# Stacked graph neural network layers with edge-wise attention and segment sums

A Trainium2 kernel in raw Bass, and a series of changes to it. Each change is traced through the code, then its result is given.

The kernel runs several graph layers, each with dense phases over 49 node tiles and an edge pass over 440 visits, where a visit pairs 512 edges with one block of 128 destination nodes. In an edge pass the sync queue loads indices and features into rings, the gpsimd queue gathers source rows, and the tensor engine forms squared distances, spreads per-node values to edges, and reduces edge values into PSUM. The scalar engine turns squares into one-hot matrices and takes exponentials, while the vector engine computes logits, running maxima, weighted values and the sums per block. The tensor, scalar and vector engines each run a software-pipelined body, in which `after`, `now`, `before`, `earlier` and `oldest` stand for visits i + 1 down to i - 3. Counting semaphores, mostly one increment per visit, order the engines and guard buffer slots and PSUM banks.

## The inputs

The reference program's inputs, by name, type and shape:

~~~text
x: float32 [6250, 128]
src: int32 [200000]
dst: int32 [200000]
edge_type_8: int32 [200000]
node_type_4: int32 [6250]
L0_gnn_W_k: float32 [4, 128, 128]
L0_gnn_W_q: float32 [4, 128, 128]
L0_gnn_W_v: float32 [4, 128, 128]
L0_gnn_W_pre: float32 [4, 128, 128]
L0_gnn_W_a: float32 [4, 128, 128]
L0_gnn_rel_att: float32 [4, 8, 32, 32]
L0_gnn_rel_msg: float32 [4, 8, 32, 32]
L0_gnn_rel_pri: float32 [4, 8]
L0_gnn_skip: float32 [4]
L1_gnn_ln1_g: float32 [128]
L1_gnn_ln1_b: float32 [128]
L1_gnn_W: float32 [128, 128]
L1_gnn_att_src: float32 [4, 32]
L1_gnn_att_dst: float32 [4, 32]
L1_gnn_gat_b: float32 [128]
L1_gnn_ln2_g: float32 [128]
L1_gnn_ln2_b: float32 [128]
L1_gnn_w1: float32 [128, 256]
L1_gnn_b1: float32 [256]
L1_gnn_w2: float32 [256, 128]
L1_gnn_b2: float32 [128]
L2_gnn_weight: float32 [128, 128]
L2_gnn_bias: float32 [128]
L3_gnn_Wq: float32 [128, 128]
L3_gnn_Wk: float32 [128, 128]
L3_gnn_Wv: float32 [128, 128]
L3_gnn_Wo: float32 [128, 128]
L3_gnn_bo: float32 [128]
L3_gnn_W1: float32 [256, 128]
L3_gnn_b1: float32 [256]
L3_gnn_W2: float32 [128, 256]
L3_gnn_b2: float32 [128]
L3_gnn_bn1_w: float32 [128]
L3_gnn_bn1_b: float32 [128]
L3_gnn_bn2_w: float32 [128]
L3_gnn_bn2_b: float32 [128]
~~~

## The kernel

This version passes the check below. Parts that the changes do not touch are left out, as marked.

~~~python
from contextlib import ExitStack, contextmanager
import numpy as np
import concourse.bass as bass
from concourse import mybir
ALU = mybir.AluOpType
ACT = mybir.ActivationFunctionType
AX = mybir.AxisListType
F32 = mybir.dt.float32
BF16 = mybir.dt.bfloat16
I32 = mybir.dt.int32
P = 128
N = 6250
NT = -(-N // P)
NP = NT * P
TAIL = N - (NT - 1) * P
E = 200000
G = 4
GE = G * P
NG = -(-E // GE)
NV = -(-(NG + NT - 1) // G) * G
VC = 4
VP = NV // VC
D = 128
R = 8
T = 4
BIG = 2.0 ** 100
LN_EPS = 1e-5
LAM = 0.3
SLOPE = 0.2
def bcast(ap, shape):
    return ap.unsqueeze(len(ap.shape)).broadcast_to(shape)
class Phase:
    def __init__(self, nc, name, ctx):
        self.nc, self.name, self.ctx, self.sems = nc, name, ctx, []
    def sb(self, name, shape, dt=F32):
        return self.ctx.enter_context(self.nc.sbuf_tensor(f"{self.name}_{name}", shape, dt))
    def ps(self, name, shape, dt=F32):
        return self.ctx.enter_context(self.nc.psum_tensor(f"{self.name}_{name}", shape, dt))
    def sem(self, name):
        self.sems.append(self.nc.alloc_semaphore(f"{self.name}_{name}"))
        return self.sems[-1]
# ... lines 42 to 48 left out
class Chain:
    def __init__(self, eng, sem):
        self.eng, self.sem, self.n = eng, sem, 0
    def __call__(self, ins):
        self.n += 1
        ins.then_inc(self.sem, 1)
        self.eng.wait_ge(self.sem, self.n)
def node_tiles(eng, body):
# ... lines 57 to 62 left out
def known(t, least):
    return not isinstance(t, int) or t >= least
class LayerNorm:
# ... lines 66 to 70 left out
    def vector(self, nc, dve):
# ... lines 72 to 74 left out
        link(nc.vector.tensor_scalar(self.mean[:], self.mean[:], 1.0 / D, None, ALU.mult))
        nc.vector.tensor_tensor(self.out, self.x, bcast(self.mean[:], shape), ALU.subtract).then_inc(self.centred, 1)
        dve.wait_ge(self.squared, 1)
        link(nc.vector.reduce_sum(self.var[:], self.square, AX.X))
# ... lines 79 to 90 left out
    def scalar(self, nc, act):
# ... lines 92 to 94 left out
        nc.scalar.activation(self.var[:], self.var[:], ACT.Sqrt).then_inc(self.std_ready, 1)
def plan_visits(nc, c, edge, dram, res):
    with phase(nc, "plan") as p:
        ends_i, ends_b, ends_f = p.sb("ends_i", [1, 2, NG], I32), p.sb("ends_b", [1, 2, NG], I32), p.sb("ends_f", [1, 2, NG])
# ... lines 99 to 120 left out
        with nc.Block() as block:
            @block.sync
            def _(sp):
                sp.dma_start(ends_i[:], edge["ends"].rearrange("(o k) g -> o k g", o=1)).then_inc(loaded, 16)
                sp.dma_start(vis[:], c["visit_ids"]).then_inc(loaded, 16)
                sp.dma_start(git[:], c["group_ids"][:, 0:NG].broadcast_to([P, NG])).then_inc(loaded, 16)
                sp.dma_start(his[:, 0:n_hist], edge["src"].rearrange("g e -> (g e)").rearrange("(p j) -> p j", p=P)).then_inc(loaded, 16)
                sp.wait_ge(plan_ready, 1)
                with nc.allow_non_contiguous_dma(reason="a few hundred block numbers, once"):
                    sp.dma_start(dram["blocks"].rearrange("(c p) -> p c", c=VC), bvi[:]).then_inc(idx_stored, 16)
                sp.wait_ge(idx_stored, 16)
                sp.dma_start(res["blocks"][:], dram["blocks"].rearrange("(o v) -> o v", o=1)).then_inc(block_row_in, 16)
                for k in range(VC):
                    sp.wait_ge(made, k + 1)
# ... lines 135 to 143 left out
            def _(pool):
                pool.wait_ge(plan_ready, 1)
                for k in range(VC):
                    for out, tab in ((dst_g, "dst"), (src_g, "src"), (et_g, "et")):
                        pool.indirect_dma_start(out[:, k, :], None, edge[tab],
                                                bass.IndirectOffsetOnAxis(ap=tvi[:, k:k + 1], axis=0)).then_inc(gathered[k], 16)
            @block.tensor
            def _(pe):
# ... lines 152 to 163 left out
            def _(dve):
# ... lines 165 to 193 left out
                def take(k):
                    dve.wait_ge(turned, k + 1)
                    vs = slice(k * VP, (k + 1) * VP)
                    for ps, out in zip(ps_t, cols):
                        ins = nc.vector.tensor_copy(out[:, vs, :], ps[:].rearrange("p g v -> p v g"))
                    ins.then_inc(taken, 1)
                for k in range(VC):
                    s = k % 2
# ... lines 202 to 221 left out
def edge_pass(nc, name, c, dram, res, table, idx, width, heads, dot, softmax, acc, q=None, hist=None):
# ... lines 223 to 226 left out
    RING = 8
    SLOTS = 4
    with phase(nc, name) as p:
# ... lines 230 to 243 left out
        ends_hi, ends_lo = p.sb("ends_hi", [P, G, 5], BF16), p.sb("ends_lo", [P, G, 5], BF16)
        top_hi, top_lo = p.sb("top_hi", [P, 4], BF16), p.sb("top_lo", [P, 4], BF16)
        absent = p.sb("absent", [P, 1])
        turns = p.sb("turns", [1, 2])
        top = p.sb("top", [P, 4])
        drop, fade = p.sb("drop", [P, 2, 4]), p.sb("fade", [P, 2, 4])
        wv = p.sb("wv", [P, 2, G, aw])
        lo_hot, hi_hot = p.sb("lo_hot", [P, 2, G, P], BF16), p.sb("hi_hot", [P, 2, G, NT], BF16)
        ps_pick, ps_pick_t = p.ps("ps_pick", [P, GE]), p.ps("ps_pick_t", [P, GE])
        ps_turn, ps_back = p.ps("ps_turn", [4, GE]), p.ps("ps_back", [P, 512])
        ps_ref = p.ps("ps_ref", [P, 512]) if softmax else None
        ps_top, ps_sum = p.ps("ps_top", [P, 512]), p.ps("ps_sum", [P, 512])
        ps_hist = p.ps("ps_hist", [P, 512]) if hist is not None else None
        ps_q = p.ps("ps_q", [P, GE]) if dot or not softmax else ps_top[:, 256:512]
        idx_in = [p.sem(f"idx_in{k}") for k in range(RING)]
        feat_in = [p.sem(f"feat_in{k}") for k in range(SLOTS)]
        seg_in = [p.sem(f"seg_in{k}") for k in range(SLOTS)]
        rows_in = [p.sem(f"rows_in{k}") for k in range(RING)]
        (squares_done, pick_done, pick_t_done, q_done, prod_done, logit_done, turn_done, run_done, back_done, marked_done,
         top_part, absent_done, top_done, drop_done, ref_done, gap_part, gap_done, weight_done, wv_done, fade_done,
         sum_done, faded, acc_done, one, hot_done, hist_done, top_kept, gate, ends_done, ends_high, top_high,
         top_split, pick_b_done, pick_tb_done, edge_logit, zeroed) = (p.sem(n) for n in (
            "squares_done", "pick_done", "pick_t_done", "q_done", "prod_done", "logit_done", "turn_done", "run_done",
# ... lines 267 to 269 left out
        def visits(eng, body, ahead):
            for i in range(-ahead, RING):
                body(i, i % RING, i // RING)
            with eng.Fori(1, NV // RING - 1) as it:
                for k in range(RING):
                    body(it * RING + k, k, it)
            for i in range(NV - RING, NV + 3):
                body(i, i % RING, i // RING)
        def at(i, k, it, d):
            if isinstance(i, int):
                if not 0 <= i + d < NV:
                    return None
                u, s, t = i + d, (i + d) % RING, (i + d) // RING
            else:
                u, s, t = i + d, (k + d) % RING, it + (k + d) // RING
            return u, s, t, s % SLOTS, t * (RING // SLOTS) + s // SLOTS
        def up_to(count):
            return min(count, NV) if isinstance(count, int) else count
        def block_of(eng, u):
            return eng.value_load(res["blocks"][0:1, bass.ds(u, 1)], min_val=0, max_val=NT - 1)
        wv4 = wv[:].rearrange("p s g (h w) -> p s g h w", w=hw) if weighted else None
        with nc.Block() as block:
            @block.sync
            def _(sp):
                def body(i, k, it):
                    if v := at(i, k, it, 0):
                        u, s, t, _, _ = v
                        if known(u, RING):
                            sp.wait_ge(rows_in[s], t * 64)
                        sp.dma_start(idx_r[:, s, :], idx[:, bass.ds(u, 1), :].rearrange("p v g -> p (v g)")).then_inc(idx_in[s], 16)
                    if (v := at(i, k, it, -3)) is None:
                        return
                    u, s, t, s4, t4 = v
                    if known(u, SLOTS):
                        sp.wait_ge(squares_done, u - (SLOTS - 1))
                    sp.dma_start(feat_r[:, s4, :], dram["feat"][bass.ds(u, 1)].rearrange("v f e -> (v f) e")).then_inc(feat_in[s4], 16)
                    if softmax:
                        if known(u, SLOTS):
                            sp.wait_ge(run_done, u - (SLOTS - 1))
                            sp.wait_ge(marked_done, u - (SLOTS - 1))
                        sp.dma_start(flag_r[:, s4, :], dram["flag"][bass.ds(u, 1), :].broadcast_to([4, GE])).then_inc(seg_in[s4], 16)
                        sp.dma_start(last_r[:, s4, :], dram["last"][:, bass.ds(u, 1), :].rearrange("p v g -> p (v g)")).then_inc(seg_in[s4], 16)
                visits(sp, body, 0)
            @block.gpsimd
            def _(pool):
                nc.gpsimd.memset(turns[:], 0.0).then_inc(one, 1)
                pool.wait_ge(one, 1)
                def body(i, k, it):
                    if (v := at(i, k, it, 0)) is None:
                        return
                    u, s, t, _, _ = v
                    pool.wait_ge(idx_in[s], t * 16 + 16)
                    if known(u, RING):
                        pool.wait_ge(wv_done if weighted else sum_done, u - (RING - 1))
                    if known(u, 1):
                        pool.wait_ge(gate, u)
                    nc.gpsimd.tensor_tensor(turns[:, 0:1], turns[:, 1:2], turns[:, 1:2], ALU.add).then_inc(gate, 1)
                    for g in range(G):
                        pool.indirect_dma_start(rows[:, s, g, :], None, table,
                                                bass.IndirectOffsetOnAxis(ap=idx_r[:, s, g:g + 1], axis=0)).then_inc(rows_in[s], 16)
                visits(pool, body, 0)
            @block.tensor
            def _(pe):
# ... lines 333 to 338 left out
                def squares(v):
                    u, s, t, s4, t4 = v
                    pe.wait_ge(feat_in[s4], t4 * 16 + 16)
                    if known(u, 1):
                        if weighted:
                            pe.wait_ge(pick_tb_done if softmax else pick_t_done, u)
                        pe.wait_ge(pick_done, u)
                    if weighted:
                        nc.tensor.matmul(ps_pick_t[:], c["col_feat"], feat_r[:, s4, :], start=True, stop=True)
                    for g in range(G):
                        mm = nc.tensor.matmul(ps_pick[:, g * P:(g + 1) * P], feat_r[:, s4, g * P:(g + 1) * P],
                                              c["col_feat"], start=True, stop=True)
                    mm.then_inc(squares_done, 1)
                def await_maxima(v):
                    u, s, t, s4, t4 = v
                    pe.wait_ge(run_done, u + 1)
                    if known(u, 1):
                        pe.wait_ge(marked_done, u)
                def turn_back(v):
                    u, s, t, s4, t4 = v
                    for g in range(G):
                        mm = nc.tensor.transpose(ps_back[:, g * 4:(g + 1) * 4], run[:, g * P:(g + 1) * P], c["ident"][0:4, 0:4])
                    mm.then_inc(back_done, 1)
                def spread_max(v):
                    u, s, t, s4, t4 = v
                    pe.wait_ge(top_split, u + 1)
                    pe.wait_ge(pick_tb_done, u + 1)
                    if known(u, 1):
                        pe.wait_ge(gap_part, u)
                    for g in range(G):
                        for part in (top_hi, top_lo):
                            mm = nc.tensor.matmul(ps_ref[:, g * 4:(g + 1) * 4], pick_tb[:, s4, g * P:(g + 1) * P], part[:],
                                                  start=part is top_hi, stop=part is top_lo)
                    mm.then_inc(ref_done, 1)
                def spread_q(v, b):
                    u, s, t, s4, t4 = v
                    qw = D if dot else 12
                    pe.wait_ge(pick_t_done if dot else pick_tb_done, u + 1)
                    if known(u, 1):
                        pe.wait_ge(prod_done, u)
                    for g in range(G):
                        hot = pick_t[:, s % 2, g * P:(g + 1) * P] if dot else pick_tb[:, s4, g * P:(g + 1) * P]
                        mm = nc.tensor.matmul(ps_q[:, g * qw:(g + 1) * qw], hot,
                                              q[:, bass.ds(b * qw, qw)], start=True, stop=True)
                    mm.then_inc(q_done, 1)
                def turn_logits(v):
                    u, s, t, s4, t4 = v
                    pe.wait_ge(logit_done, u + 1)
                    if known(u, 1):
                        pe.wait_ge(run_done, u)
                    for g in range(G):
                        mm = nc.tensor.transpose(ps_turn[:, g * P:(g + 1) * P], logit[:, s4, g * 4:(g + 1) * 4], c["ident"])
                    mm.then_inc(turn_done, 1)
# ... lines 392 to 400 left out
                    for g in range(G):
                        rhs = wv[:, s % 2, g, :] if weighted else rows[:, s, g, :]
                        mm = nc.tensor.matmul(ps_sum[:, 0:aw], pick[:, s4, g * P:(g + 1) * P], rhs, start=g == 0, stop=g == G - 1)
                    mm.then_inc(sum_done, 1)
                def block_max(v):
                    u, s, t, s4, t4 = v
                    pe.wait_ge(marked_done, u + 1)
                    if known(u, 1):
                        pe.wait_ge(top_done, u)
                    if not dot:
                        pe.wait_ge(prod_done, up_to(u + 2))
                    pe.wait_ge(pick_b_done, u + 1)
                    for g in range(G):
                        for part in (ends_hi, ends_lo):
                            mm = nc.tensor.matmul(ps_top[:, 0:5], pick_b[:, s4, g * P:(g + 1) * P], part[:, g, :],
                                                  start=g == 0 and part is ends_hi, stop=g == G - 1 and part is ends_lo)
                    mm.then_inc(top_part, 1)
                def count_sources(v):
                    u, s, t, s4, t4 = v
                    pe.wait_ge(hot_done, u + 2)
                    for g in range(G):
                        mm = nc.tensor.matmul(ps_hist[:, 0:NT], lo_hot[:, s % 2, g, :], hi_hot[:, s % 2, g, :],
                                              start=False, stop=False, skip_group_check=True)
                    mm.then_inc(hist_done, 1)
                def body(i, k, it):
                    after, now, before, earlier, oldest = (at(i, k, it, d) for d in (1, 0, -1, -2, -3))
                    if softmax and before:
                        await_maxima(before)
                    if after:
                        squares(after)
                    if softmax and before:
                        turn_back(before)
                    if weighted and after:
                        block = block_of(pe, after[0])
                    if oldest:
                        sum_rows(oldest)
                    if softmax and earlier:
                        spread_max(earlier)
                    if softmax and now:
                        turn_logits(now)
                    if hist is not None and before:
                        count_sources(before)
                    if softmax and before:
                        block_max(before)
                    if weighted and after:
                        spread_q(after, block)
                visits(pe, body, 1)
            @block.scalar
            def _(act):
                def one_hot(out, squares, done):
                    nc.scalar.activation(out, squares[:], ACT.Relu, bias=1.0, scale=-1.0).then_inc(done, 1)
                def shrink(v):
                    u, s, t, s4, t4 = v
                    act.wait_ge(drop_done, u + 1)
                    if known(u, 2):
                        act.wait_ge(acc_done, u - 1)
                    nc.scalar.activation(fade[:, s % 2, :], drop[:, s % 2, :], ACT.Exp).then_inc(fade_done, 1)
                def weights(v):
                    u, s, t, s4, t4 = v
                    act.wait_ge(gap_done, u + 1)
                    if known(u, 2):
                        act.wait_ge(sum_done, u - 1)
                    nc.scalar.activation(wv4[:, s % 2, :, :, hd], gap[:].rearrange("p (g h) -> p g h", g=G), ACT.Exp).then_inc(weight_done, 1)
                def body(i, k, it):
                    after, earlier = at(i, k, it, 1), at(i, k, it, -2)
                    if after:
                        u, s, t, s4, t4 = after
                        act.wait_ge(squares_done, u + 1)
                        if dot:
                            if known(u, 2):
                                act.wait_ge(q_done, u - 1)
                            one_hot(pick_t[:, s % 2, :], ps_pick_t, pick_t_done)
                        if softmax:
                            if known(u, SLOTS):
                                act.wait_ge(ref_done, u - (SLOTS - 1))
                            one_hot(pick_tb[:, s4, :], ps_pick_t, pick_tb_done)
                    if softmax and earlier:
                        shrink(earlier)
                    if after:
                        if known(u, SLOTS):
                            act.wait_ge(sum_done, u - (SLOTS - 1))
                        if softmax:
                            one_hot(pick_b[:, s4, :], ps_pick, pick_b_done)
                        one_hot(pick[:, s4, :], ps_pick, pick_done)
                    if weighted and earlier:
                        weights(earlier)
                visits(act, body, 1)
            @block.vector
            def _(dve):
                if softmax:
                    nc.vector.memset(ends_lo[:, :, 4], 0.0).then_inc(zeroed, 1)
                if hist is not None:
                    nc.vector.memset(lo_hot[:, 0, 0, :], 0.0)
                    nc.vector.memset(hi_hot[:, 0, 0, :], 0.0).then_inc(hot_done, 1)
                def running_max(v):
                    u, s, t, s4, t4 = v
# ... lines 497 to 499 left out
                def ends_a(v):
                    u, s, t, s4, t4 = v
                    dve.wait_ge(back_done, u + 1)
                    nc.vector.tensor_tensor(ends[:], ps_back[:, 0:4 * G].rearrange("p (g h) -> p g h", g=G),
                                            bcast(last_r[:, s4, :], [P, G, 4]), ALU.mult).then_inc(ends_done, 1)
                def ends_b(v):
                    u, s, t, s4, t4 = v
# ... lines 507 to 513 left out
                def logits_a(v):
                    u, s, t, s4, t4 = v
                    dve.wait_ge(rows_in[s], t * 64 + 64)
                    dve.wait_ge(q_done, u + 1)
                    if known(u, 1):
                        dve.wait_ge(logit_done, u)
                    if dot:
                        nc.vector.tensor_tensor(prod[:].rearrange("p (g d) -> p g d", g=G), rows[:, s, :, 0:D],
                                                ps_q[:].rearrange("p (g d) -> p g d", g=G), ALU.mult).then_inc(prod_done, 1)
                    else:
                        nc.vector.reduce_sum(prod[:, 0:4 * G].rearrange("p (g h) -> p g h", g=G),
                                             ps_q[:, 0:12 * G].rearrange("p (g k h) -> p g h k", g=G, k=3), AX.X).then_inc(prod_done, 1)
                def logits_a2(v):
                    u, s, t, s4, t4 = v
                    if not dot:
                        dve.wait_ge(prod_done, u + 1)
                        nc.vector.tensor_tensor(prod[:, 4 * G:8 * G].rearrange("p (g h) -> p g h", g=G),
                                                rows[:, s].rearrange("p g (h w) -> p g h w", w=hw)[:, :, :, hd],
                                                prod[:, 0:4 * G].rearrange("p (g h) -> p g h", g=G), ALU.add).then_inc(edge_logit, 1)
                def logits_b(v):
                    u, s, t, s4, t4 = v
                    dve.wait_ge(prod_done, u + 1)
                    if known(u, SLOTS):
                        dve.wait_ge(gap_done, u - (SLOTS - 1))
                    if dot:
                        nc.vector.reduce_sum(logit[:, s4, :], prod[:].rearrange("p (k d) -> p k d", d=hd), AX.X).then_inc(logit_done, 1)
                    else:
                        dve.wait_ge(edge_logit, u + 1)
                        nc.vector.scalar_tensor_tensor(logit[:, s4, :], prod[:, 4 * G:8 * G], SLOPE, prod[:, 4 * G:8 * G],
                                                       ALU.mult, ALU.max).then_inc(logit_done, 1)
                def raise_a(v):
                    u, s, t, s4, t4 = v
                    dve.wait_ge(top_part, u + 1)
                    if not dot:
                        dve.wait_ge(q_done, up_to(u + 3))
                    nc.vector.tensor_scalar(absent[:], ps_top[:, 4:5], BIG, -BIG, ALU.mult, ALU.add).then_inc(absent_done, 1)
                def raise_b(v, kept):
                    u, s, t, s4, t4 = v
                    dve.wait_ge(absent_done, u + 1)
                    if known(u, 1):
                        dve.wait_ge(top_kept, u)
                    nc.vector.scalar_tensor_tensor(top[:], ps_top[:, 0:4], absent[:, 0:1], kept, ALU.add, ALU.max).then_inc(top_done, 1)
                def raise_c(v, kept):
                    u, s, t, s4, t4 = v
                    dve.wait_ge(top_done, u + 1)
                    nc.vector.tensor_copy(top_hi[:], top[:]).then_inc(top_high, 1)
                    nc.vector.tensor_tensor(drop[:, s % 2, :], kept, top[:], ALU.subtract).then_inc(drop_done, 1)
                def raise_d(v, kept):
                    u, s, t, s4, t4 = v
                    dve.wait_ge(top_high, u + 1)
                    nc.vector.tensor_tensor(top_lo[:], top[:], top_hi[:], ALU.subtract).then_inc(top_split, 1)
                    dve.wait_ge(drop_done, u + 1)
                    nc.vector.tensor_scalar(kept, top[:], 1.0, None, ALU.mult).then_inc(top_kept, 1)
                def gap_a(v):
                    u, s, t, s4, t4 = v
                    dve.wait_ge(ref_done, u + 1)
                    nc.vector.tensor_tensor(gap[:], logit[:, s4, :], ps_ref[:, 0:4 * G], ALU.subtract).then_inc(gap_part, 1)
                def gap_b(v):
                    u, s, t, s4, t4 = v
                    if softmax:
                        dve.wait_ge(gap_part, u + 1)
                        nc.vector.tensor_scalar(gap[:], gap[:], 60.0, None, ALU.min).then_inc(gap_done, 1)
                    else:
                        dve.wait_ge(logit_done, u + 1)
                        nc.vector.tensor_scalar(gap[:], logit[:, s4, :], -5.0, 5.0, ALU.max, ALU.min).then_inc(gap_done, 1)
                def fade_sums(v, blk):
                    u, s, t, s4, t4 = v
                    dve.wait_ge(fade_done, u + 1)
                    if known(u, 1):
                        dve.wait_ge(acc_done, u)
                    nc.vector.tensor_tensor(blk.rearrange("p (h w) -> p h w", w=hw), blk.rearrange("p (h w) -> p h w", w=hw),
                                            bcast(fade[:, s % 2, :], [P, heads, hw]), ALU.mult).then_inc(faded, 1)
                def add_sums(v, blk):
                    u, s, t, s4, t4 = v
                    if softmax:
                        dve.wait_ge(faded, u + 1)
                    elif known(u, 1):
                        dve.wait_ge(acc_done, u)
                    dve.wait_ge(sum_done, u + 1)
                    nc.vector.tensor_tensor(blk, blk, ps_sum[:, 0:aw], ALU.add).then_inc(acc_done, 1)
                def weigh(v):
                    u, s, t, s4, t4 = v
                    dve.wait_ge(weight_done, u + 1)
                    w = s % 2
                    vals = (rows[:, s, :, D:2 * D].rearrange("p g (h d) -> p g h d", d=hd) if dot
                            else rows[:, s].rearrange("p g (h w) -> p g h w", w=hw)[:, :, :, 0:hd])
                    nc.vector.tensor_tensor(wv4[:, w, :, :, 0:hd], vals, bcast(wv4[:, w, :, :, hd], [P, G, heads, hd]),
                                            ALU.mult).then_inc(wv_done, 1)
                def digits(v):
                    u, s, t, s4, t4 = v
                    if known(u, 2):
                        dve.wait_ge(hist_done, u)
                    elif u == 0:
                        dve.wait_ge(hist_done, 1)
                    for hot, digit, n in ((lo_hot, "src_lo", P), (hi_hot, "src_hi", NT)):
                        ins = nc.vector.tensor_tensor(hot[:, s % 2], c["iota_bf"][:, 0:n].unsqueeze(1).broadcast_to([P, G, n]),
                                                      bcast(res[digit][:, bass.ds(u * G, G)], [P, G, n]), ALU.is_equal)
                    ins.then_inc(hot_done, 1)
                def body(i, k, it):
                    after, now, before, earlier = (at(i, k, it, d) for d in (1, 0, -1, -2))
                    if softmax and before:
                        kept = res["top"][:, bass.ds(block_of(dve, before[0]) * 4, 4)]
                    if earlier:
                        blk = acc[:, bass.ds(block_of(dve, earlier[0]) * aw, aw)]
                    if softmax and before:
                        raise_a(before)
                        raise_b(before, kept)
                    if weighted and after:
                        logits_a(after)
                    if softmax and earlier:
                        fade_sums(earlier, blk)
                    if softmax and now:
                        ends_a(now)
                    if softmax and before:
                        raise_c(before, kept)
                    if weighted and after:
                        logits_a2(after)
                    if softmax and now:
                        ends_b(now)
                    if weighted and after:
# ... lines 634 to 651 left out
                if hist is not None:
                    dve.wait_ge(hist_done, NV + 1)
                    nc.vector.tensor_copy(hist, ps_hist[:, 0:NT]).then_inc(one, 1)
class TurnedRows:
    def __init__(self, p, nc, c, x, typed=None, tag=""):
# ... lines 657 to 681 left out
    def copy(self, act, t, s):
        act.wait_ge(self.turned, t + 1)
        if known(t, 2):
            act.wait_ge(self.made, t - 1)
        self.nc.scalar.activation(self.rows[:, s], self.ps[:], ACT.Copy).then_inc(self.copied, 1)
def norm_phase(nc, name, x, out, square, **how):
    with phase(nc, name) as p:
# ... lines 689 to 691 left out
            def _(dve):
                ln.vector(nc, dve)
            @block.scalar
            def _(act):
                ln.scalar(nc, act)
# ... lines 697 to 700 left out
def typed_tables(nc, c, w, h, typed, q, dram):
    with phase(nc, "l0pre") as p:
# ... lines 703 to 715 left out
        with nc.Block() as block:
# ... lines 717 to 739 left out
            def _(pool):
                node_tiles(pool, lambda t, s, turn: tr.stage(pool, t, s))
# ... lines 742 to 745 left out
                def body(t, s, turn):
                    tr.turn(pe, t, s)
                    pe.wait_ge(tr.copied, t + 1)
                    if known(t, 1):
                        pe.wait_ge(kv_copied, t)
                        pe.wait_ge(q_taken, t)
                        pe.wait_ge(pre_taken, t)
                    for i in range(2):
                        for y in range(T):
                            mm = nc.tensor.matmul(ps_kv[:, i, 0:P], wkv[:, y, i, :], tr.rows[:, s, y, :], start=y == 0, stop=y == T - 1)
                    mm.then_inc(kv_made, 1)
                    for y in range(T):
                        mm = nc.tensor.matmul(ps_qp[:, 0, :], tr.rows[:, s, y, :], wqp[:, y, :, :], start=y == 0, stop=y == T - 1)
                    mm.then_inc(tr.made, 1)
                    pe.wait_ge(kv_copied, t + 1)
                    if known(t, 1):
                        pe.wait_ge(rel_k, t)
                        pe.wait_ge(rel_v, t)
                    for i in range(2):
                        for half in range(2):
                            mm = nc.tensor.matmul(ps_rel[2 * i + half][:], kv_t[:, s, i, :], rel[:, i, 4 * half:4 * half + 4, :],
                                                  start=True, stop=True)
                    mm.then_inc(rel_made, 1)
                node_tiles(pe, body)
            @block.scalar
            def _(act):
                def body(t, s, turn):
                    tr.copy(act, t, s)
                    act.wait_ge(kv_made, t + 1)
                    if known(t, 2):
                        act.wait_ge(rel_made, t - 1)
                    nc.scalar.activation(kv_t[:, s], ps_kv[:, :, 0:P], ACT.Copy).then_inc(kv_copied, 1)
                    act.wait_ge(tr.made, t + 1)
                    if known(t, 2):
                        act.wait_ge(stored[s], turn * 32)
                    nc.scalar.activation(pre[:, s], ps_qp[:, 0, D:2 * D], ACT.Copy).then_inc(pre_taken, 1)
                    nc.scalar.activation(tile(q, t), ps_qp[:, 0, 0:D], ACT.Copy).then_inc(q_taken, 1)
                    act.wait_ge(rel_made, t + 1)
                    for half in range(2):
                        ins = nc.scalar.activation(out[:, s, 4 * half:4 * half + 4, 1, :], ps_rel[2 + half][:], ACT.Copy)
                    ins.then_inc(rel_v, 1)
                node_tiles(act, body)
            @block.vector
            def _(dve):
# ... lines 790 to 794 left out
                for r in range(R):
                    block_r = rel[:, 0, r, :].rearrange("p (h f) -> p h f", f=32)
                    ins = nc.vector.tensor_tensor(block_r, block_r, bcast(pri[:, :, r], [P, 4, 32]), ALU.mult)
                ins.then_inc(scaled, 1)
                def body(t, s, turn):
                    dve.wait_ge(rel_made, t + 1)
                    if known(t, 2):
                        dve.wait_ge(stored[s], turn * 32)
                    for half in range(2):
                        ins = nc.vector.tensor_copy(out[:, s, 4 * half:4 * half + 4, 0, :], ps_rel[half][:])
                    ins.then_inc(rel_k, 1)
                node_tiles(dve, body)
def typed_output(nc, c, w, x, h, typed, acc, mix, dram):
    with phase(nc, "l0post") as p:
        wa = p.sb("wa", [P, T, D])
# ... lines 810 to 816 left out
        with nc.Block() as block:
# ... lines 818 to 833 left out
                def body(t, s, turn):
                    tr.turn(pe, t, s)
                    pe.wait_ge(tr.copied, t + 1)
                    if known(t, 2):
                        pe.wait_ge(done, t - 1)
                    for y in range(T):
                        mm = nc.tensor.matmul(ps_out[:, s, 0:D], tr.rows[:, s, y, :], wa[:, y, :], start=y == 0, stop=y == T - 1)
                    mm.then_inc(tr.made, 1)
                node_tiles(pe, body)
            @block.vector
            def _(dve):
# ... lines 845 to 863 left out
                def body(t, s, turn):
                    dve.wait_ge(tr.made, t + 1)
                    nc.vector.scalar_tensor_tensor(tile(x, t), ps_out[:, s, 0:D], alpha[:, bass.ds(t, 1)], tile(x, t),
                                                   ALU.mult, ALU.add).then_inc(done, 1)
                node_tiles(dve, body)
def gat_tables(nc, c, w, g, acc, top, ad, dram):
    with phase(nc, "l1pre") as p:
        wt = p.sb("wt", [P, D])
# ... lines 872 to 880 left out
        with nc.Block() as block:
            @block.sync
            def _(sp):
# ... lines 884 to 886 left out
                sp.wait_ge(table_ready, 1)
                sp.dma_start(dram["gat"].rearrange("(t p) f -> p t f", p=P), acc.rearrange("p (t f) -> p t f", t=NT)).then_inc(table_out, 16)
                sp.wait_ge(table_out, 16)
            @block.scalar
# ... lines 891 to 900 left out
                def body(t, s, turn):
                    tr.turn(pe, t, s)
                    pe.wait_ge(tr.copied, t + 1)
                    if known(t, 2):
                        pe.wait_ge(done, t - 1)
                    nc.tensor.matmul(ps_out[:, s, 0:D], tr.rows[:, s, 0, :], wt[:], start=True, stop=True).then_inc(tr.made, 1)
                node_tiles(pe, body)
            @block.vector
            def _(dve):
                link = Chain(dve, steps)
                def body(t, s, turn):
                    dve.wait_ge(tr.made, t + 1)
                    nc.vector.tensor_scalar(acc[:, bass.ds(t * 132, 132)].rearrange("p (h w) -> p h w", w=33)[:, :, 0:32],
                                            ps_out[:, s, 0:D].rearrange("p (h f) -> p h f", f=32), 1.0, None, ALU.mult).then_inc(done, 1)
# ... lines 915 to 940 left out
                link(nc.vector.tensor_tensor(acc4[:, :, :, 0:32], acc4[:, :, :, 0:32], bcast(a_self[:], [P, NT, 4, 32]), ALU.mult))
def gat_output(nc, c, w, h, acc, g):
    with phase(nc, "l1post") as p:
        bias = p.sb("bias", [P, D])
# ... lines 945 to 959 left out
def feed_forward(nc, name, c, w1, b1, w2, b2, func, x, into):
    with phase(nc, name) as p:
# ... lines 962 to 967 left out
        with nc.Block() as block:
# ... lines 969 to 980 left out
                def body(t, s, turn):
                    tr.turn(pe, t, s)
                    pe.wait_ge(tr.copied, t + 1)
                    if known(t, 1):
                        pe.wait_ge(hid_done, t)
                    for j in range(2):
                        mm = nc.tensor.matmul(ps_hid[:, j, 0:P], w1s[:, j * D:(j + 1) * D], tr.rows[:, s, 0, :], start=True, stop=True)
                    mm.then_inc(tr.made, 1)
                    pe.wait_ge(hid_done, t + 1)
                    if known(t, 2):
                        pe.wait_ge(done, t - 1)
                    for j in range(2):
                        mm = nc.tensor.matmul(ps_out[:, s, 0:D], hidden[:, s, j, :], w2s[:, j, :], start=j == 0, stop=j == 1)
                    mm.then_inc(out_made, 1)
                node_tiles(pe, body)
            @block.scalar
            def _(act):
                act.wait_ge(loaded, 64)
                def body(t, s, turn):
                    tr.copy(act, t, s)
                    act.wait_ge(tr.made, t + 1)
                    if known(t, 2):
                        act.wait_ge(out_made, t - 1)
                    for j in range(2):
                        ins = nc.scalar.activation(hidden[:, s, j, :], ps_hid[:, j, 0:P], func, bias=b1s[:, j:j + 1])
                    ins.then_inc(hid_done, 1)
                node_tiles(act, body)
            @block.vector
            def _(dve):
                dve.wait_ge(loaded, 64)
                nc.vector.tensor_tensor(into, into, b2s[:].unsqueeze(1).broadcast_to([P, NT, D]), ALU.add).then_inc(biased, 1)
                dve.wait_ge(biased, 1)
                def body(t, s, turn):
                    dve.wait_ge(out_made, t + 1)
                    nc.vector.tensor_tensor(tile(into, t), tile(into, t), ps_out[:, s, 0:D], ALU.add).then_inc(done, 1)
                node_tiles(dve, body)
def conv_table(nc, h, out_deg, part, dram):
    with phase(nc, "l2pre") as p:
        steps, clipped, rooted, ready, stored = (p.sem(n) for n in ("steps", "clipped", "rooted", "ready", "stored"))
        with nc.Block() as block:
# ... lines 1021 to 1025 left out
            def _(dve):
# ... lines 1027 to 1030 left out
                nc.vector.memset(part[:, :, D:D + 1], 1.0)
                nc.vector.tensor_tensor(part[:, :, 0:D], h, bcast(out_deg, [P, NT, D]), ALU.mult).then_inc(ready, 1)
            @block.sync
            def _(sp):
                sp.wait_ge(ready, 1)
                sp.dma_start(dram["conv"].rearrange("(t p) f -> p t f", p=P), part).then_inc(stored, 16)
                sp.wait_ge(stored, 16)
def conv_output(nc, c, w, x, acc, g):
    with phase(nc, "l2post") as p:
        wt, bias, deg = p.sb("wt", [P, D]), p.sb("bias", [P, D]), p.sb("deg", [P, NT])
# ... lines 1041 to 1059 left out
                def body(t, s, turn):
                    tr.turn(pe, t, s)
                    pe.wait_ge(tr.copied, t + 1)
                    if known(t, 2):
                        pe.wait_ge(done, t - 1)
                    nc.tensor.matmul(ps_out[:, s, 0:D], tr.rows[:, s, 0, :], wt[:], start=True, stop=True).then_inc(tr.made, 1)
# ... lines 1066 to 1073 left out
                def body(t, s, turn):
                    dve.wait_ge(tr.made, t + 1)
                    nc.vector.scalar_tensor_tensor(tile(g, t), ps_out[:, s, 0:D], deg[:, bass.ds(t, 1)], bias[:],
                                                   ALU.mult, ALU.add).then_inc(done, 1)
# ... lines 1078 to 1102 left out
                def body(t, s, turn):
                    tr.copy(act, t, s)
                    act.wait_ge(kv_taken, t + 1)
                    nc.scalar.activation(tile(q, t), ps_out[s][:, 0:D], ACT.Copy, scale=0.25).then_inc(q_taken, 1)
# ... lines 1107 to 1113 left out
                def body(t, s, turn):
                    tr.turn(pe, t, s)
                    pe.wait_ge(tr.copied, t + 1)
                    if known(t, 2):
                        pe.wait_ge(q_taken, t - 1)
                        pe.wait_ge(kv_taken, t - 1)
                    nc.tensor.matmul(ps_out[s][:, 0:3 * D], tr.rows[:, s, 0, :], wt[:], start=True, stop=True).then_inc(tr.made, 1)
# ... lines 1121 to 1123 left out
                def body(t, s, turn):
                    dve.wait_ge(tr.made, t + 1)
                    if known(t, 2):
                        dve.wait_ge(stored[s], turn * 16)
                    nc.vector.tensor_copy(kv[:, s], ps_out[s][:, D:3 * D]).then_inc(kv_taken, 1)
# ... lines 1129 to 1151 left out
                def body(t, s, turn):
                    tr.turn(pe, t, s)
                    pe.wait_ge(tr.copied, t + 1)
                    if known(t, 2):
                        pe.wait_ge(done, t - 1)
                    nc.tensor.matmul(ps_out[:, s, 0:D], tr.rows[:, s, 0, :], wt[:], start=True, stop=True).then_inc(tr.made, 1)
# ... lines 1158 to 1168 left out
                def body(t, s, turn):
                    dve.wait_ge(tr.made, t + 1)
                    nc.vector.tensor_tensor(tile(out, t), tile(out, t), ps_out[:, s, 0:D], ALU.add).then_inc(done, 1)
# ... lines 1172 to 1218 left out
def graph_layers(nc, w, consts, out):
    dram = {
        "blocks": nc.dram_tensor("visit_blocks", (NV,), I32).ap(),
        "feat": nc.dram_tensor("visit_features", (NV, 5, GE), BF16).ap(),
        "idx_typed": nc.dram_tensor("visit_typed_sources", (P, NV, G), I32).ap(),
        "idx_src": nc.dram_tensor("visit_sources", (P, NV, G), I32).ap(),
        "last": nc.dram_tensor("visit_segment_ends", (P, NV, G), BF16).ap(),
        "flag": nc.dram_tensor("visit_flags", (NV, GE), BF16).ap(),
        "kv_typed": nc.dram_tensor("kv_typed", (NT, P, R * 2 * D), F32).ap(),
        "pre": nc.dram_tensor("pre_rows", (P, NT, D), F32).ap(),
        "gat": nc.dram_tensor("gat_rows", (NP, 132), F32).ap(),
        "conv": nc.dram_tensor("conv_rows", (NP, D + 1), F32).ap(),
        "kv": nc.dram_tensor("kv_rows", (NT, P, 2 * D), F32).ap(),
    }
    with ExitStack() as ctx:
        def sb(name, shape, dt=F32):
            return ctx.enter_context(nc.sbuf_tensor(name, shape, dt))
# ... lines 1236 to 1345 left out
            def _(act):
                ln.scalar(nc, act)
def kernel(**inputs):
# ... lines 1349 to 1377 left out
    for pre, group, aps in (("in_", arrays, w), ("const_", consts, cs)):
        for name, a in group.items():
            feeds[pre + name] = a
            aps[name] = nc.dram_tensor(pre + name, a.shape, mybir.dt.from_np(a.dtype), kind="ExternalInput").ap()
    out = nc.dram_tensor("out_0_dram", (N, D), F32, kind="ExternalOutput").ap()
# ... lines 1383 to 1386 left out
~~~

## The check

Each version is built for the chip and then run in the instruction-level simulator with its race detector on. The run must end, and the outputs must be finite and agree with the reference within bounds. A version can fail by a data race (a PSUM bank conflict among them), a semaphore race, a deadlock, NaN or inf, wrong values, a read of memory that it has not written, or a refusal by the build. The simulator fills memory that was never written with NaN and refuses most reads of bytes that still belong to an earlier tile.

## Change 1, to the kernel above

~~~diff
--- before.py
+++ after.py
@@ -252,9 +252,8 @@
         ps_pick, ps_pick_t = p.ps("ps_pick", [P, GE]), p.ps("ps_pick_t", [P, GE])
         ps_turn, ps_back = p.ps("ps_turn", [4, GE]), p.ps("ps_back", [P, 512])
         ps_ref = p.ps("ps_ref", [P, 512]) if softmax else None
-        ps_top, ps_sum = p.ps("ps_top", [P, 512]), p.ps("ps_sum", [P, 512])
-        ps_hist = p.ps("ps_hist", [P, 512]) if hist is not None else None
-        ps_q = p.ps("ps_q", [P, GE]) if dot or not softmax else ps_top[:, 256:512]
+        ps_q, ps_top, ps_sum = p.ps("ps_q", [P, GE]), p.ps("ps_top", [P, 512]), p.ps("ps_sum", [P, 512])
+        ps_hist = ps_top[:, 256:512]
         idx_in = [p.sem(f"idx_in{k}") for k in range(RING)]
         feat_in = [p.sem(f"feat_in{k}") for k in range(SLOTS)]
         seg_in = [p.sem(f"seg_in{k}") for k in range(SLOTS)]
@@ -283,8 +282,6 @@
             else:
                 u, s, t = i + d, (k + d) % RING, it + (k + d) // RING
             return u, s, t, s % SLOTS, t * (RING // SLOTS) + s // SLOTS
-        def up_to(count):
-            return min(count, NV) if isinstance(count, int) else count
         def block_of(eng, u):
             return eng.value_load(res["blocks"][0:1, bass.ds(u, 1)], min_val=0, max_val=NT - 1)
         wv4 = wv[:].rearrange("p s g (h w) -> p s g h w", w=hw) if weighted else None
@@ -407,8 +404,6 @@
                     pe.wait_ge(marked_done, u + 1)
                     if known(u, 1):
                         pe.wait_ge(top_done, u)
-                    if not dot:
-                        pe.wait_ge(prod_done, up_to(u + 2))
                     pe.wait_ge(pick_b_done, u + 1)
                     for g in range(G):
                         for part in (ends_hi, ends_lo):
@@ -418,6 +413,8 @@
                 def count_sources(v):
                     u, s, t, s4, t4 = v
                     pe.wait_ge(hot_done, u + 2)
+                    if known(u, 1):
+                        pe.wait_ge(top_done, u)
                     for g in range(G):
                         mm = nc.tensor.matmul(ps_hist[:, 0:NT], lo_hot[:, s % 2, g, :], hi_hot[:, s % 2, g, :],
                                               start=False, stop=False, skip_group_check=True)
@@ -476,14 +473,14 @@
                             one_hot(pick_tb[:, s4, :], ps_pick_t, pick_tb_done)
                     if softmax and earlier:
                         shrink(earlier)
+                    if weighted and earlier:
+                        weights(earlier)
                     if after:
                         if known(u, SLOTS):
                             act.wait_ge(sum_done, u - (SLOTS - 1))
                         if softmax:
                             one_hot(pick_b[:, s4, :], ps_pick, pick_b_done)
                         one_hot(pick[:, s4, :], ps_pick, pick_done)
-                    if weighted and earlier:
-                        weights(earlier)
                 visits(act, body, 1)
             @block.vector
             def _(dve):
@@ -544,8 +541,6 @@
                 def raise_a(v):
                     u, s, t, s4, t4 = v
                     dve.wait_ge(top_part, u + 1)
-                    if not dot:
-                        dve.wait_ge(q_done, up_to(u + 3))
                     nc.vector.tensor_scalar(absent[:], ps_top[:, 4:5], BIG, -BIG, ALU.mult, ALU.add).then_inc(absent_done, 1)
                 def raise_b(v, kept):
                     u, s, t, s4, t4 = v
@@ -605,9 +600,11 @@
                         dve.wait_ge(hist_done, u)
                     elif u == 0:
                         dve.wait_ge(hist_done, 1)
-                    for hot, digit, n in ((lo_hot, "src_lo", P), (hi_hot, "src_hi", NT)):
-                        ins = nc.vector.tensor_tensor(hot[:, s % 2], c["iota_bf"][:, 0:n].unsqueeze(1).broadcast_to([P, G, n]),
-                                                      bcast(res[digit][:, bass.ds(u * G, G)], [P, G, n]), ALU.is_equal)
+                    for g in range(G):
+                        nc.vector.tensor_scalar(lo_hot[:, s % 2, g, :], c["iota_bf"][:, 0:P], res["src_lo"][:, bass.ds(u * G + g, 1)],
+                                                None, ALU.is_equal)
+                        ins = nc.vector.tensor_scalar(hi_hot[:, s % 2, g, :], c["iota_bf"][:, 0:NT],
+                                                      res["src_hi"][:, bass.ds(u * G + g, 1)], None, ALU.is_equal)
                     ins.then_inc(hot_done, 1)
                 def body(i, k, it):
                     after, now, before, earlier = (at(i, k, it, d) for d in (1, 0, -1, -2))
~~~

The change gives ps_q its own bank, places ps_hist in columns 256 to 512 of ps_top, drops two waits, adds a top_done wait to count_sources, moves weights earlier and compares digits per group. Two things are to be checked: whether count_sources' matmuls stay off the ps_top bank while raise_a and raise_b read it, and whether ps_hist keeps its running counts across block_max's start=True matmuls.

`count_sources` for visit u starts behind `pe.wait_ge(top_done, u)`. That count comes from raise_b of visit u - 1, which follows raise_a of u - 1 on the vector engine. raise_a of u waits for top_part at u + 1, raised by block_max(u), which the tensor engine issues behind count_sources(u); matmuls complete in program order. Both writers are therefore done before the reads of u, and the next writer waits for those reads, so the first place holds.

top_done rises only in raise_b, so a pass that counts past visit 0 also runs block_max. Its opening matmul, `start=g == 0 and part is ends_hi`, writes columns 0 to 5 on 128 partitions. By the PSUM page of the Trainium skill this clears the written-bits of the whole 2 KiB bank in every quadrant, columns 256 to 512 included. In the next visit the `start=False` matmul of g = 0 finds clear bits and overwrites 49 columns; g = 1 to 3 add.

After 440 visits `nc.vector.tensor_copy(hist, ps_hist[:, 0:NT])` delivers the counts of visit 439 alone, which are wrong values.

Verdict: it gives wrong values.

Result: the version gave wrong values.

~~~text
output 0 (6250, 128): relative error 4.499e-01 (under 2e-2 is asked for); farthest at (231, 55): 9.819942474365234 for 0.672161340713501
~~~

## Change 2, to the kernel above

~~~diff
--- before.py
+++ after.py
@@ -407,8 +407,6 @@
                     pe.wait_ge(marked_done, u + 1)
                     if known(u, 1):
                         pe.wait_ge(top_done, u)
-                    if not dot:
-                        pe.wait_ge(prod_done, up_to(u + 2))
                     pe.wait_ge(pick_b_done, u + 1)
                     for g in range(G):
                         for part in (ends_hi, ends_lo):
~~~

The change removes the wait on prod_done from block_max in the pass where dot is false, so its matmuls into ps_top no longer wait there for the reads of ps_q. Two things are to be checked: whether logits_a has finished reading ps_q, in the same bank, before block_max writes, and whether raise_a and raise_b read ps_top only while no spread_q matmul writes that bank.

In the pass concerned, ps_q is `ps_top[:, 256:512]`. spread_q(u + 1) fills it in tensor body u, and logits_a(u + 1) reads it and raises prod_done to u + 2. block_max(u) writes the bank in body u + 1. Ahead of it in that body stands turn_logits(now), for visit u + 1, whose `pe.wait_ge(logit_done, u + 1)` asks for u + 2. Only logits_b raises logit_done, and logits_b(u + 1) first executes `dve.wait_ge(prod_done, u + 1)`, a count of u + 2. The read of ps_q is therefore complete before block_max(u) is issued. For u = 439 there is no visit 440, and body 439 already waited for logit_done at 440.

raise_a(u) waits for top_part at u + 1 and for `q_done, up_to(u + 3)`, so spread_q(u + 2), which is issued behind block_max(u), has finished too. The next tensor write to the bank is block_max(u + 1), behind `pe.wait_ge(top_done, u)`, a count of u + 1 that raise_b(u) supplies after its read. spread_q(u + 3) is issued behind that block_max. Both reads lie between two tensor writes that semaphores order.

Verdict: it passes the check.

Result: the version passed the check.

## Change 3, on top of change 2

This one passes the check and is taken as given; a later change starts from it.

~~~diff
--- before.py
+++ after.py
@@ -250,11 +250,11 @@
         wv = p.sb("wv", [P, 2, G, aw])
         lo_hot, hi_hot = p.sb("lo_hot", [P, 2, G, P], BF16), p.sb("hi_hot", [P, 2, G, NT], BF16)
         ps_pick, ps_pick_t = p.ps("ps_pick", [P, GE]), p.ps("ps_pick_t", [P, GE])
+        ps_hist = p.ps("ps_hist", [P, 512]) if hist is not None else None
         ps_turn, ps_back = p.ps("ps_turn", [4, GE]), p.ps("ps_back", [P, 512])
         ps_ref = p.ps("ps_ref", [P, 512]) if softmax else None
+        ps_q = p.ps("ps_q", [P, GE]) if dot else ps_back[:, 256:512]
         ps_top, ps_sum = p.ps("ps_top", [P, 512]), p.ps("ps_sum", [P, 512])
-        ps_hist = p.ps("ps_hist", [P, 512]) if hist is not None else None
-        ps_q = p.ps("ps_q", [P, GE]) if dot or not softmax else ps_top[:, 256:512]
         idx_in = [p.sem(f"idx_in{k}") for k in range(RING)]
         feat_in = [p.sem(f"feat_in{k}") for k in range(SLOTS)]
         seg_in = [p.sem(f"seg_in{k}") for k in range(SLOTS)]
@@ -283,8 +283,6 @@
             else:
                 u, s, t = i + d, (k + d) % RING, it + (k + d) // RING
             return u, s, t, s % SLOTS, t * (RING // SLOTS) + s // SLOTS
-        def up_to(count):
-            return min(count, NV) if isinstance(count, int) else count
         def block_of(eng, u):
             return eng.value_load(res["blocks"][0:1, bass.ds(u, 1)], min_val=0, max_val=NT - 1)
         wv4 = wv[:].rearrange("p s g (h w) -> p s g h w", w=hw) if weighted else None
@@ -354,6 +352,8 @@
                     pe.wait_ge(run_done, u + 1)
                     if known(u, 1):
                         pe.wait_ge(marked_done, u)
+                    if not dot:
+                        pe.wait_ge(prod_done, min(u + 2, NV) if isinstance(u, int) else u + 2)
                 def turn_back(v):
                     u, s, t, s4, t4 = v
                     for g in range(G):
@@ -436,10 +436,10 @@
                         spread_max(earlier)
                     if softmax and now:
                         turn_logits(now)
+                    if softmax and before:
+                        block_max(before)
                     if hist is not None and before:
                         count_sources(before)
-                    if softmax and before:
-                        block_max(before)
                     if weighted and after:
                         spread_q(after, block)
                 visits(pe, body, 1)
@@ -474,14 +474,14 @@
                             one_hot(pick_tb[:, s4, :], ps_pick_t, pick_tb_done)
                     if softmax and earlier:
                         shrink(earlier)
+                    if weighted and earlier:
+                        weights(earlier)
                     if after:
                         if known(u, SLOTS):
                             act.wait_ge(sum_done, u - (SLOTS - 1))
                         if softmax:
                             one_hot(pick_b[:, s4, :], ps_pick, pick_b_done)
                         one_hot(pick[:, s4, :], ps_pick, pick_done)
-                    if weighted and earlier:
-                        weights(earlier)
                 visits(act, body, 1)
             @block.vector
             def _(dve):
@@ -542,8 +542,6 @@
                 def raise_a(v):
                     u, s, t, s4, t4 = v
                     dve.wait_ge(top_part, u + 1)
-                    if not dot:
-                        dve.wait_ge(q_done, up_to(u + 3))
                     nc.vector.tensor_scalar(absent[:], ps_top[:, 4:5], BIG, -BIG, ALU.mult, ALU.add).then_inc(absent_done, 1)
                 def raise_b(v, kept):
                     u, s, t, s4, t4 = v
@@ -603,9 +601,11 @@
                         dve.wait_ge(hist_done, u)
                     elif u == 0:
                         dve.wait_ge(hist_done, 1)
-                    for hot, digit, n in ((lo_hot, "src_lo", P), (hi_hot, "src_hi", NT)):
-                        ins = nc.vector.tensor_tensor(hot[:, s % 2], c["iota_bf"][:, 0:n].unsqueeze(1).broadcast_to([P, G, n]),
-                                                      bcast(res[digit][:, bass.ds(u * G, G)], [P, G, n]), ALU.is_equal)
+                    for g in range(G):
+                        nc.vector.tensor_scalar(lo_hot[:, s % 2, g, :], c["iota_bf"][:, 0:P], res["src_lo"][:, bass.ds(u * G + g, 1)],
+                                                None, ALU.is_equal)
+                        ins = nc.vector.tensor_scalar(hi_hot[:, s % 2, g, :], c["iota_bf"][:, 0:NT],
+                                                      res["src_hi"][:, bass.ds(u * G + g, 1)], None, ALU.is_equal)
                     ins.then_inc(hot_done, 1)
                 def body(i, k, it):
                     after, now, before, earlier = (at(i, k, it, d) for d in (1, 0, -1, -2))
~~~

## Change 4, on top of change 3

~~~diff
--- before.py
+++ after.py
@@ -347,15 +347,13 @@
                         mm = nc.tensor.matmul(ps_pick[:, g * P:(g + 1) * P], feat_r[:, s4, g * P:(g + 1) * P],
                                               c["col_feat"], start=True, stop=True)
                     mm.then_inc(squares_done, 1)
-                def await_maxima(v):
+                def turn_back(v):
                     u, s, t, s4, t4 = v
                     pe.wait_ge(run_done, u + 1)
                     if known(u, 1):
                         pe.wait_ge(marked_done, u)
                     if not dot:
                         pe.wait_ge(prod_done, min(u + 2, NV) if isinstance(u, int) else u + 2)
-                def turn_back(v):
-                    u, s, t, s4, t4 = v
                     for g in range(G):
                         mm = nc.tensor.transpose(ps_back[:, g * 4:(g + 1) * 4], run[:, g * P:(g + 1) * P], c["ident"][0:4, 0:4])
                     mm.then_inc(back_done, 1)
@@ -422,18 +420,16 @@
                     mm.then_inc(hist_done, 1)
                 def body(i, k, it):
                     after, now, before, earlier, oldest = (at(i, k, it, d) for d in (1, 0, -1, -2, -3))
-                    if softmax and before:
-                        await_maxima(before)
                     if after:
                         squares(after)
                     if softmax and before:
                         turn_back(before)
-                    if weighted and after:
-                        block = block_of(pe, after[0])
                     if oldest:
                         sum_rows(oldest)
                     if softmax and earlier:
                         spread_max(earlier)
+                    if weighted and after:
+                        block = block_of(pe, after[0])
                     if softmax and now:
                         turn_logits(now)
                     if softmax and before:
@@ -543,12 +539,14 @@
                     u, s, t, s4, t4 = v
                     dve.wait_ge(top_part, u + 1)
                     nc.vector.tensor_scalar(absent[:], ps_top[:, 4:5], BIG, -BIG, ALU.mult, ALU.add).then_inc(absent_done, 1)
-                def raise_b(v, kept):
-                    u, s, t, s4, t4 = v
+                def raise_b(v):
+                    u, s, t, s4, t4 = v
+                    kept = res["top"][:, bass.ds(block_of(dve, u) * 4, 4)]
                     dve.wait_ge(absent_done, u + 1)
                     if known(u, 1):
                         dve.wait_ge(top_kept, u)
                     nc.vector.scalar_tensor_tensor(top[:], ps_top[:, 0:4], absent[:, 0:1], kept, ALU.add, ALU.max).then_inc(top_done, 1)
+                    return kept
                 def raise_c(v, kept):
                     u, s, t, s4, t4 = v
                     dve.wait_ge(top_done, u + 1)
@@ -572,15 +570,20 @@
                     else:
                         dve.wait_ge(logit_done, u + 1)
                         nc.vector.tensor_scalar(gap[:], logit[:, s4, :], -5.0, 5.0, ALU.max, ALU.min).then_inc(gap_done, 1)
-                def fade_sums(v, blk):
-                    u, s, t, s4, t4 = v
+                def sums_of(v):
+                    return acc[:, bass.ds(block_of(dve, v[0]) * aw, aw)]
+                def fade_sums(v):
+                    u, s, t, s4, t4 = v
+                    blk = sums_of(v)
                     dve.wait_ge(fade_done, u + 1)
                     if known(u, 1):
                         dve.wait_ge(acc_done, u)
                     nc.vector.tensor_tensor(blk.rearrange("p (h w) -> p h w", w=hw), blk.rearrange("p (h w) -> p h w", w=hw),
                                             bcast(fade[:, s % 2, :], [P, heads, hw]), ALU.mult).then_inc(faded, 1)
+                    return blk
                 def add_sums(v, blk):
                     u, s, t, s4, t4 = v
+                    blk = blk if softmax else sums_of(v)
                     if softmax:
                         dve.wait_ge(faded, u + 1)
                     elif known(u, 1):
@@ -609,17 +612,14 @@
                     ins.then_inc(hot_done, 1)
                 def body(i, k, it):
                     after, now, before, earlier = (at(i, k, it, d) for d in (1, 0, -1, -2))
-                    if softmax and before:
-                        kept = res["top"][:, bass.ds(block_of(dve, before[0]) * 4, 4)]
-                    if earlier:
-                        blk = acc[:, bass.ds(block_of(dve, earlier[0]) * aw, aw)]
+                    kept = blk = None
                     if softmax and before:
                         raise_a(before)
-                        raise_b(before, kept)
+                        kept = raise_b(before)
                     if weighted and after:
                         logits_a(after)
                     if softmax and earlier:
-                        fade_sums(earlier, blk)
+                        blk = fade_sums(earlier)
                     if softmax and now:
                         ends_a(now)
                     if softmax and before:
~~~

The change folds await_maxima into turn_back, after squares, and moves the block_of loads closer to their uses in spread_q, raise_b, fade_sums and add_sums. Two things are to be checked: whether squares needs nothing that the run_done, marked_done and prod_done waits used to order before it, and whether kept and blk name the right visit's block at every use, with and without softmax.

squares reads feat_r and `c["col_feat"]` and writes ps_pick and ps_pick_t. Its own waits cover these: feat_in for the load, and pick_done with pick_tb_done or pick_t_done for the scalar engine's reads of the previous visit. The feature slot is refilled behind squares_done. run_done, marked_done and prod_done concern run, ps_turn and the ps_back bank, ps_q included, none of which squares touches. They still stand ahead of turn_back's transposes. squares already preceded turn_back in the version it starts from, so issuing it before those waits only removes a delay and gives no new dependence.

raise_b(before) loads `block_of(dve, u)` with u equal to before[0], the index of the removed line, and returns kept to raise_c(before, kept) under the same `softmax and before`. With softmax, fade_sums(earlier) builds blk from `v[0]`, that is earlier[0], and returns it for add_sums. Without softmax fade_sums is not called and blk is None; `blk = blk if softmax else sums_of(v)` then loads the block of the visit being added. On the tensor engine block is still loaded for after[0], ahead of spread_q(after, block). Every use names its visit's own block.

Verdict: it passes the check.

Result: the version passed the check.

## Change 5, to the kernel above

~~~diff
--- before.py
+++ after.py
@@ -354,6 +354,8 @@
                     pe.wait_ge(run_done, u + 1)
                     if known(u, 1):
                         pe.wait_ge(marked_done, u)
+                    if not dot:
+                        pe.wait_ge(prod_done, min(u + 2, NV) if isinstance(u, int) else u + 2)
                 def turn_back(v):
                     u, s, t, s4, t4 = v
                     for g in range(G):
~~~

The change makes await_maxima also wait on prod_done, for u + 2 capped at NV, in the pass where dot is false. Two things are to be checked: whether the vector engine can reach that prod_done count without needing tensor-engine work issued after the wait, and whether the count asked for never exceeds NV, in the unrolled visits and inside the Fori loop alike.

await_maxima(u) opens tensor body u + 1 and now asks for prod_done at u + 2, from logits_a(u + 1) in vector body u. That step needs q_done at u + 2, from spread_q(u + 1), the last work of tensor body u. Only raise_a(u - 1) and raise_b(u - 1) precede it in its body; they need block_max(u - 1), also of tensor body u, and the same q_done.

Vector body u - 1 must finish first. Its ends_a(u - 1) uses turn_back(u - 1), and its blk belongs to visit u - 3, whose sum_rows is in tensor body u. A gap_a(u - 1) cannot be there, since spread_max(u - 1) needs top_split from raise_d(u - 1), which follows raise_c in vector body u; spread_max(u - 2) is in tensor body u. run_done at u + 1 was awaited here already. Nothing needed is queued behind the wait.

NV is 440, and logits_a raises prod_done once per visit. For integers the request is `min(u + 2, NV)`: 440 for both u = 438 and u = 439. The loop runs i from 8 to 431, so u is at most 430 and the request at most 432.

Verdict: it passes the check.

Result: the version passed the check.

## Change 6, on top of change 2

~~~diff
--- before.py
+++ after.py
@@ -407,6 +407,8 @@
                     pe.wait_ge(marked_done, u + 1)
                     if known(u, 1):
                         pe.wait_ge(top_done, u)
+                    if not dot:
+                        pe.wait_ge(prod_done, up_to(u + 2))
                     pe.wait_ge(pick_b_done, u + 1)
                     for g in range(G):
                         for part in (ends_hi, ends_lo):
@@ -542,8 +544,6 @@
                 def raise_a(v):
                     u, s, t, s4, t4 = v
                     dve.wait_ge(top_part, u + 1)
-                    if not dot:
-                        dve.wait_ge(q_done, up_to(u + 3))
                     nc.vector.tensor_scalar(absent[:], ps_top[:, 4:5], BIG, -BIG, ALU.mult, ALU.add).then_inc(absent_done, 1)
                 def raise_b(v, kept):
                     u, s, t, s4, t4 = v
~~~

The change puts the prod_done wait back into block_max and removes the q_done wait from raise_a, both for the pass where dot is false. Two things are to be checked: whether block_max writes ps_top only after logits_a has read ps_q in the same bank, and whether raise_a and raise_b read ps_top only while no spread_q matmul writes that bank.

logits_a(u + 1) reads ps_q, columns 256 onward of the ps_top bank, and raises prod_done to u + 2. block_max(u) again waits for `prod_done, up_to(u + 2)` before its first matmul into columns 0 to 5, and spread_q(u + 1) lies ahead of it in tensor program order. The first place holds.

In tensor body u + 1, block_max(u) raises top_part to u + 1, and spread_q(u + 2) follows at once with four matmuls of 12 columns each into the same bank. spread_q(u + 2) waits for pick_tb_done at u + 3 and prod_done at u + 2; the latter is already met by block_max's own wait. Neither count concerns raise_a(u) or raise_b(u). On the other side, raise_a(u) now waits for top_part at u + 1 alone, which says nothing of the four matmuls issued after block_max.

Take u = 0: the vector engine is released by top_part at 1 and reads `ps_top[:, 4:5]` while spread_q(2) may be writing columns 256 to 304. The PSUM page of the Trainium skill counts any two engines in one bank and quadrant as a collision, disjoint columns included, so these accesses race on the chip too.

Verdict: it fails with a data race.

Result: the version failed with a data race.

~~~text
PsumBankConflict: PSUM bank conflict (core 0): DVE READ(edges1_ps_top) and the earlier PE WRITE(edges1_ps_top) both use PSUM bank 5, partitions 0-31, and nothing orders them: the earlier instruction is PE instruction #17852 and engine DVE is only synchronized with PE instructions through #17848. Two engines may not access one 2048-byte PSUM bank within the same 32-partition quadrant at the same time, reads included and whether or not their bytes overlap (here partitions 0-127 on PE and 0-127 on DVE): the bank is one single-ported RAM per partition and the hardware does not arbitrate. On trn2 the NEFF runs to completion and NRT reports TRAINIUM_NC_ERROR_TYPE_PSUM_COLLISION (NRT_EXEC_COMPLETED_WITH_ERR, code 1004), a colliding read can return corrupted data and a colliding Activation or DVE write is mostly dropped; measured for every pairing of a PE write, an Activation read or write and a DVE read or write in one block, clean across quadrants and across banks. Order the two with a semaphore wait, or put them on different banks. (neuron-cc's scheduler fences such pairs, in a pass concourse does not run; Tile serializes the accesses to each PSUM bank.)
[cut]
~~~
